# A change to a kernel

A Trainium2 kernel in raw Bass. Each change is traced through the code before it is run; then its result is given, and at the end why.

## The inputs

From the reference program:

~~~python
kernel_name = 'mk_cond_resid_d2_seqx_r4_4d42ba'
~~~

The reference program's inputs, by name, type and shape:

~~~text
x: float32 [32, 256, 256]
cond_1024: float32 [32, 256]
L0_cond_base_up: float32 [256, 256]
L0_cond_base_down: float32 [256, 256]
L0_cond_ln_gamma: float32 [256]
L0_cond_ln_beta: float32 [256]
L0_cond_W1: float32 [256, 256]
L0_cond_bias1: float32 [256]
L0_cond_W2: float32 [256, 8192]
L0_cond_bias2: float32 [8192]
L1_cond_W: float32 [256, 512]
L1_cond_b: float32 [256]
L1_cond_alpha: float32 [256]
~~~

## The kernel

This version passes the check below.

~~~python
from contextlib import ExitStack
import concourse.bass as bass
from concourse import mybir
F32 = mybir.dt.float32
BF16 = mybir.dt.bfloat16
F16 = mybir.dt.float16
F32R = mybir.dt.float32r
ACT = mybir.ActivationFunctionType
ALU = mybir.AluOpType
AX = mybir.AxisListType
P = 128
EPS = 1e-5
GATE_BESIDE = {9: ((0, 1, "lh0"),), 10: ((0, 1, "lh1"),), 11: ((1, 1, "lh0"),), 12: ((1, 1, "lh1"),),
               13: ((0, 1, "hl0"),), 14: ((0, 1, "hl1"), (1, 1, "hl"), (0, 0, "hh")),
               15: ((0, 0, "lh"), (0, 0, "hl"), (1, 0, "hh"), (1, 0, "lh"), (1, 0, "hl"))}
GATE_ALONE = {9: ((0, 1, "lh"), (1, 1, "lh")), 10: ((0, 1, "hl"),), 11: ((1, 1, "hl"), (0, 0, "hh")),
              12: ((1, 0, "hh"), (0, 0, "lh")), 13: ((1, 0, "lh"), (0, 0, "hl")), 14: ((1, 0, "hl"),)}
WARM_UP = 20
VARIANCE = 6
def build(nc, x, cond, base_up, base_down, gamma, beta, W1, bias1, W2, bias2, W, b, alpha, out):
    B, T, D = x.shape
    C = D // P
    R = W2.shape[1] // (4 * D)
    TB = 512 // B
    NBLK = T // TB
    TOK = B * TB
    BG = P // R
    G = B // BG
    HALF = TOK // 2
    TILE_B = P // TB
    TILES = TOK // P
    assert C == 2 and G == 2 and TILES == 4 and NBLK % 2 == 0 and NBLK >= 6
    with ExitStack() as ctx:
        def sb(name, shape, dt=F32):
            return ctx.enter_context(nc.sbuf_tensor(name, shape, dt))
        def bank(name):
            return ctx.enter_context(nc.psum_tensor(name, [P, 512], F32))
        def sem(name):
            return ctx.enter_context(nc.semaphore(name))
        pre_gate = [[bank(f"pre_gate{p}{m}") for m in range(C)] for p in range(2)]
        mlp = [bank(f"mlp{m}") for m in range(C)]
        spare = bank("spare")
        turn = bank("turn")
        ident = sb("ident", [P, P])
        mask = sb("mask", [P, TILE_B, TB])
        w_nat = sb("w_nat", [P, C, 2 * D])
        wT = sb("wT", [P, 2 * C, D])
        wh_rest = sb("wh_rest", [P, C, D])
        wh_part = sb("wh_part", [P, 3, C, D], BF16)
        down = sb("down", [P, C, D])
        up_nat = sb("up_nat", [P, C, D])
        upT = sb("upT", [P, C, D])
        down_hi, down_lo = (sb(f"down_{w}", [P, C, D], F32R) for w in ("hi", "lo"))
        up_hi, up_lo = (sb(f"up_{w}", [P, C, D], F32R) for w in ("hi", "lo"))
        wz_hi, wz_lo = (sb(f"wz_{w}", [P, C, D], F32R) for w in ("hi", "lo"))
        ones_bf = sb("ones_bf", [P, TOK], BF16)
        b_rows = sb("b_rows", [P, D])
        b_rest = sb("b_rest", [P, D])
        b_hi = sb("b_hi", [P, D], BF16)
        b_mid = sb("b_mid", [P, D], BF16)
        b_part = sb("b_part", [P, D], BF16)
        w1 = sb("w1", [P, C, D])
        w2 = sb("w2", [P, 2, 2, C, 4, P * R // 2])
        biasT = sb("biasT", [P, 4, C, R])
        w_all = sb("w_all", [P, 2, P * R])
        adapt = sb("adapt", [P, 4, C, B, R])
        a1T = sb("a1T", [P, G, D])
        b2T = sb("b2T", [P, G, D])
        cond_sb = sb("cond_sb", [B, D])
        cond_sq = sb("cond_sq", [B, D])
        cond_n = sb("cond_n", [B, D])
        stat = sb("stat", [B, 8])
        cols = sb("cols", [P, 4, C])
        leak_col = sb("leak_col", [P, C])
        condT = sb("condT", [P, C, B])
        cT = sb("cT", [P, C, B])
        hidT0 = sb("hidT0", [P, C, B])
        x_nat = sb("x_nat", [P, 2, TILES, D])
        xT = sb("xT", [P, 2, C, TOK])
        u_sb = sb("u_sb", [P, G, 2, P])
        v_sb = sb("v_sb", [P, G, 2, P])
        x_hi, x_lo = (sb(f"x_{w}", [P, C, TOK], F32R) for w in ("hi", "lo"))
        hid = sb("hid", [P, C, TOK])
        hid_hi, hid_lo = (sb(f"hid_{w}", [P, C, TOK], F32R) for w in ("hi", "lo"))
        z_hi, z_lo = (sb(f"z_{w}", [P, C, TB, B], F32R) for w in ("hi", "lo"))
        zp = sb("zp", [P, 2, C, TB, B, 2])
        h_all = sb("h_all", [P, 2, C, TB, B])
        yT = w2[:, 0, 0, 0, :, :].rearrange("p g n -> p (g n)").rearrange("p (a c t) -> p a c t", a=2, c=C)
        y_nat = w2[:, 0, 0, 1, :, :].rearrange("p g n -> p (g n)").rearrange("p (a q d) -> p a q d", a=2, q=TILES)
        gl = sb("gl", [P, C, B, 2])
        pre = [sb("pre0", [P, B, 2]), spare[:, 0:2 * B].rearrange("p (b j) -> p b j", j=2)]
        h_hi = sb("h_hi", [P, C, B], F16)
        h_lo = sb("h_lo", [P, C, B], F16)
        s_small, s_b, s_w, s_base, s_w1, s_bias2, s_x0 = (sem(n) for n in (
            "small_landed", "b_landed", "w_landed", "base_landed", "w1_landed", "bias2_landed", "cond_landed"))
        s_w2 = [[sem(f"w2_landed{j}{k}") for k in range(C)] for j in range(4)]
        s_zero = sem("zeroed")
        s_parts = sem("weight_parts_ready")
        s_ident, s_mask = sem("ident_ready"), sem("mask_ready")
        s_dve, s_act = sem("dve_chain"), sem("act_chain")
        s_prep_pe, s_prep_ev = sem("prep_matmul"), sem("prep_evacuated")
        s_wgen, s_wcopy = sem("adapters_made"), sem("adapters_copied")
        s_wturn, s_adapt = sem("adapters_turned"), sem("adapters_ready")
        s_rows_ps, s_rows = sem("adapter_rows_turned"), sem("adapter_rows_ready")
        s_pairs = sem("pairs_cleared")
        s_normed, s_cond = sem("conditioning_normed"), sem("conditioning_ready")
        s_hid0 = sem("adapter_hidden_ready")
        x_landed = [sem(f"x_landed{p}") for p in range(2)]
        y_stored = [sem(f"y_stored{p}") for p in range(2)]
        x_turned, x_copied = sem("x_turned"), sem("x_copied")
        y_turned, y_copied = sem("y_turned"), sem("y_copied")
        u_made, u_masked = sem("u_made"), sem("u_masked")
        v_made, v_masked = sem("v_made"), sem("v_masked")
        mid_made, hid_made = sem("mid_made"), sem("hid_made")
        mlp_made, z_made = sem("mlp_made"), sem("z_made")
        y_made = sem("y_made")
        x_hi_made, x_lo_made = sem("x_hi_made"), sem("x_lo_made")
        hid_hi_made, hid_lo_made = sem("hid_hi_made"), sem("hid_lo_made")
        z_hi_made, z_lo_made = sem("z_hi_made"), sem("z_lo_made")
        gate_in, gate_out = sem("gate_in"), sem("gate_out")
        pre_made = sem("pre_made")
        hi_made, h_made, lo_made = sem("hi_made"), sem("h_made"), sem("lo_made")
        leaked = sem("leaked")
        def wait(eng, s, value):
            if not isinstance(value, int) or value > 0:
                eng.wait_ge(s, value)
        def landed(n, p):
            return 8 * TILES * (n - p) + 16 * TILES
        def each_block(eng, body, peeled=2):
            for n in (0, 1):
                body(n, n, 0, n + 2 < NBLK, True, n >= 1)
            with eng.Fori(1, (NBLK - peeled) // 2) as i:
                for p in range(2):
                    body(2 * i + p, p, i, True, True, True)
            for n in range(NBLK - peeled, NBLK):
                body(n, n % 2, n // 2, n + 2 < NBLK, n + 1 < NBLK, True)
        block = ctx.enter_context(nc.Block())
        @block.sync
        def _(sp):
            def load_x(n, p):
                for q in range(TILES):
                    sp.dma_start(x_nat[:, p, q, :],
                                  x[q * TILE_B:(q + 1) * TILE_B, bass.ds(n * TB, TB), :]
                                  ).then_inc(x_landed[p], 16)
            def store_y(n, p, half):
                for q in (2 * half, 2 * half + 1):
                    sp.dma_start(out[q * TILE_B:(q + 1) * TILE_B, bass.ds(n * TB, TB), :],
                                 y_nat[:, p, q, :]).then_inc(y_stored[p], 16)
            def load_w2(stage, piece):
                view = W2.rearrange("(k p) (t g j n) -> k t j p g n", p=P, t=2, g=4, j=2)
                for k in range(C):
                    sp.dma_start(w2[:, stage, piece, k, :, :], view[k, 1 - stage, piece]
                                 ).then_inc(s_w2[2 * stage + piece][k], 16)
            sp.dma_start(cond_sb[:, :], cond).then_inc(s_x0, 16)
            load_x(0, 0)
            for i, v in enumerate((gamma, beta, bias1, alpha)):
                sp.dma_start(cols[:, i, :], v.rearrange("(c p) -> p c", p=P),
                             allow_slow_non_contiguous=True).then_inc(s_small, 16)
            load_x(1, 1)
            load_w2(0, 0)
            load_w2(0, 1)
            load_w2(1, 0)
            load_w2(1, 1)
            def body(n, p, i, front, mid, back):
                if not isinstance(n, int) or n + 3 < NBLK:
                    sp.wait_ge(x_turned, 2 * (n + 2))
                    load_x(n + 3, 1 - p)
                if back:
                    for half in range(2):
                        wait(sp, y_copied, 4 * (n - 1) + 2 * half + 2)
                        store_y(n - 1, 1 - p, half)
            sp.wait_ge(x_turned, 2)
            load_x(2, 0)
            each_block(sp, body, peeled=4)
            for half in range(2):
                sp.wait_ge(y_copied, 4 * (NBLK - 1) + 2 * half + 2)
                store_y(NBLK - 1, (NBLK - 1) % 2, half)
            for p in range(2):
                sp.wait_ge(y_stored[p], 16 * TILES * NBLK // 2)
        @block.gpsimd
        def _(pool):
            pool.memset(ident[:, :], 0.0).then_inc(s_ident, 1)
            pool.wait_ge(s_ident, 1)
            pool.affine_select(out=ident[:, :], in_=ident[:, :], compare_op=ALU.not_equal, fill=1.0,
                               base=0, pattern=[[-1, P]], channel_multiplier=1).then_inc(s_ident, 1)
            pool.dma_start(w_nat[:, :, :], W.rearrange("(c p) n -> p c n", p=P)).then_inc(s_w, 16)
            pool.dma_start(up_nat[:, :, :], base_up.rearrange("(c p) n -> p c n", p=P)).then_inc(s_base, 16)
            pool.dma_start(down[:, :, :], base_down.rearrange("(c p) n -> p c n", p=P)).then_inc(s_base, 16)
            pool.dma_start(w1[:, :, :], W1.rearrange("(c p) n -> p c n", p=P)).then_inc(s_w1, 16)
            pool.memset(mask[:, :, :], 1.0).then_inc(s_mask, 1)
            pool.wait_ge(s_mask, 1)
            for rows in (slice(0, P // 2), slice(P // 2, P)):
                pool.affine_select(out=mask[rows], in_=mask[rows], compare_op=ALU.is_ge, fill=0.0,
                                   base=0, pattern=[[-R, TILE_B], [0, TB]], channel_multiplier=1).then_inc(s_mask, 1)
            pool.wait_ge(s_mask, 3)
            for rows in (slice(0, P // 2), slice(P // 2, P)):
                pool.affine_select(out=mask[rows], in_=mask[rows], compare_op=ALU.is_ge, fill=0.0,
                                   base=R - 1, pattern=[[R, TILE_B], [0, TB]], channel_multiplier=-1).then_inc(s_mask, 1)
            pool.wait_ge(s_mask, 5)
            pool.memset(zp[:, :, :, :, :, 0].rearrange("p a c s b -> p (a c s b)"), 0.0).then_inc(s_pairs, 1)
        @block.tensor
        def _(pe):
            def turn_x(n, p, half):
                if half == 0:
                    pe.wait_ge(x_landed[p], landed(n, p))
                    wait(pe, x_copied, 4 * n)
                    wait(pe, x_hi_made, 4 * (n - 2))
                    wait(pe, y_copied, 4 * (n - 3))
                else:
                    pe.wait_ge(x_copied, 4 * n + 2)
                    wait(pe, x_hi_made, 4 * (n - 2) + 2 if not isinstance(n, int) or n >= 2 else 0)
                for c in range(C):
                    for q in range(2):
                        mm = pe.transpose(turn[:, (2 * c + q) * P:(2 * c + q + 1) * P],
                                          x_nat[:, p, 2 * half + q, c * P:(c + 1) * P], ident[:, :])
                mm.then_inc(x_turned, 1)
            def turn_y(n, p, half):
                pe.wait_ge(y_made, 4 * n + 2 * half + 2)
                if half == 0:
                    pe.wait_ge(x_copied, 4 * min(n + 4, NBLK) if isinstance(n, int) else 4 * (n + 4))
                    pe.wait_ge(x_hi_made, 4 * min(n + 2, NBLK - 2) if isinstance(n, int) else 4 * (n + 2))
                else:
                    pe.wait_ge(y_copied, 4 * n + 2)
                for q in range(2):
                    for c in range(C):
                        t0 = (2 * half + q) * P
                        mm = pe.transpose(turn[:, (2 * q + c) * P:(2 * q + c + 1) * P],
                                          yT[:, p, c, t0:t0 + P], ident[:, :])
                mm.then_inc(y_turned, 1)
            def project(q, src, g, made, bnk):
                for k in range(C):
                    for j in range(2):
                        t0, b0 = (2 * g + j) * P, (2 * g + j) * TILE_B
                        mm = pe.matmul(bnk[j * P // 2:(j + 1) * P // 2, g * P:(g + 1) * P],
                                       adapt[:, q, k, b0:b0 + TILE_B, :]
                                       .rearrange("p b r -> p (b r)"),
                                       src[:, k, t0:t0 + P], start=(k == 0), stop=(k == C - 1))
                if g == G - 1:
                    mm.then_inc(made, 1)
            def project_x(n, p, g, bnk=mlp[1]):
                if g == 0:
                    pe.wait_ge(x_copied, 4 * (n + 1))
                    if bnk is not spare:
                        pe.wait_ge(z_made, 4 * (n - 1) + 2)
                project(2, xT[:, p, :, :], g, u_made, bnk)
            def project_hid(n, g, bnk=mlp[0]):
                if g == 0:
                    pe.wait_ge(hid_made, 4 * (n + 1))
                    wait(pe, hid_hi_made, 4 * (n - 1) + 2 if bnk is not spare else 0)
                project(1, hid[:, :, :], g, v_made, bnk)
            def product(out_cols, weights, src, m, k, start=False, stop=False):
                return pe.matmul(out_cols, weights[:, k, m * P:(m + 1) * P], src, start=start, stop=stop,
                                 skip_group_check=True)
            def down_base_f32(p, m, k, bank):
                product(bank[:, :], down, xT[:, p, k, :], m, k, start=(k == 0))
            def up_base_f32(m, k):
                product(mlp[m][:, :], upT, hid[:, k, :], m, k, start=(k == 0))
            def parts_product(bank, w_hi, w_lo, src_hi, src_lo, m, k, part, opens):
                half = slice(0, TOK) if len(part) == 2 else slice(int(part[2]) * HALF, (int(part[2]) + 1) * HALF)
                product(bank[:, half], w_lo if part[:2] == "lh" else w_hi,
                        (src_lo if part[:2] == "hl" else src_hi)[:, half], m, k,
                        start=(opens and k == 0 and part in ("hh", "hh0")))
            def down_base(n, m, k, parts):
                for part in parts:
                    if part == "hh":
                        pe.wait_ge(x_hi_made, 4 * (n - 1))
                        if k == 0 and m == 0:
                            pe.wait_ge(z_made, 4 * n)
                        if k == 0 and m == 1:
                            pe.wait_ge(u_masked, 4 * (n + 1))
                    if part[:2] == "hl":
                        pe.wait_ge(x_lo_made, 4 * (n - 1))
                    parts_product(mlp[m], down_hi, down_lo, x_hi[:, k, :], x_lo[:, k, :], m, k, part, True)
            def up_base(n, m, k, parts):
                for part in parts:
                    if part == "hh" and k == 0:
                        pe.wait_ge(hid_hi_made, 4 * n)
                        if m == 0:
                            pe.wait_ge(v_masked, 4 * (n + 1))
                    if part[:2] == "hl":
                        pe.wait_ge(hid_lo_made, 4 * (n - 1) + 2 * (k + 1))
                    parts_product(mlp[m], up_hi, up_lo, hid_hi[:, k, :], hid_lo[:, k, :], m, k, part, True)
            def down_adapter(n, m, groups=(0, 1), banks=mlp):
                pe.wait_ge(u_masked, 4 * (n + 1))
                for g in groups:
                    mm = pe.matmul(banks[m][:, g * HALF:(g + 1) * HALF], b2T[:, g, m * P:(m + 1) * P],
                                   u_sb[:, g, :, :].rearrange("p j t -> p (j t)"), start=False, stop=(g == G - 1), skip_group_check=True)
                if G - 1 in groups:
                    mm.then_inc(mid_made, 1)
            def up_adapter(n, m, groups=(0, 1)):
                pe.wait_ge(v_masked, 4 * (n + 1))
                for g in groups:
                    mm = pe.matmul(mlp[m][:, g * HALF:(g + 1) * HALF], a1T[:, g, m * P:(m + 1) * P],
                                   v_sb[:, g, :, :].rearrange("p j t -> p (j t)"), start=False, stop=(g == G - 1), skip_group_check=True)
                if G - 1 in groups:
                    mm.then_inc(mlp_made, 1)
            def gate_bias(n, p, m):
                wait(pe, gate_out, 2 * TB * (n - 1))
                pe.matmul(pre_gate[p][m][:, :], b_part[:, m * P:(m + 1) * P], ones_bf[:, :],
                          start=True, stop=False, skip_group_check=True)
            def gate_z_f32(m, k, half, stop=False):
                pe.wait_ge(z_made, 4 - 2 * k)
                steps = slice(half * TB // 2, (half + 1) * TB // 2)
                return product(pre_gate[0][m][:, half * HALF:(half + 1) * HALF], wT[:, C:2 * C, :],
                               zp[:, 0, k, steps, :, 1].rearrange("p s b -> p (s b)"), m, k, stop=stop)
            def gate_z(n, p, m, k, parts):
                for part in parts:
                    if part[:2] == "hl":
                        pe.wait_ge(z_lo_made, 4 * n - 2 * k)
                    else:
                        pe.wait_ge(z_hi_made, 4 * n - 2 * k)
                    parts_product(pre_gate[p][m], wz_hi, wz_lo,
                                  z_hi[:, k, :, :].rearrange("p s b -> p (s b)"),
                                  z_lo[:, k, :, :].rearrange("p s b -> p (s b)"), m, k, part, False)
            def side_work(s, n, p, front, mid, back):
                q = 1 - p
                if front and s == 0:
                    turn_x(n + 2, p, 0)
                if front and s == 3:
                    turn_x(n + 2, p, 1)
                if mid and s == 0:
                    project_hid(n + 1, 0)
                if mid and s == 1:
                    project_hid(n + 1, 1)
                    up_base(n + 1, 1, 0, ("hh", "lh"))
                if mid and s == 2:
                    up_base(n + 1, 1, 0, ("hl",))
                    up_base(n + 1, 1, 1, ("hh", "lh", "hl0"))
                    gate_bias(n + 1, q, 0)
                if mid and s == 3:
                    up_base(n + 1, 1, 1, ("hl1",))
                    up_base(n + 1, 0, 0, ("hh", "lh"))
                if mid and s == 4:
                    up_adapter(n + 1, 1)
                    up_base(n + 1, 0, 0, ("hl0",))
                if mid and s == 5:
                    up_base(n + 1, 0, 0, ("hl1",))
                    up_base(n + 1, 0, 1, ("hh", "lh", "hl"))
                    gate_bias(n + 1, q, 1)
                if mid and s == 6:
                    up_adapter(n + 1, 0)
                if front and s == 7:
                    project_x(n + 2, p, 0)
                if back and s == 7:
                    turn_y(n - 1, q, 0)
                if front and s == 8:
                    project_x(n + 2, p, 1)
                if mid and s == 8:
                    gate_z(n + 1, q, 0, 1, ("hh",))
                    gate_z(n + 1, q, 1, 1, ("hh",))
                if front and s == 9:
                    down_base(n + 2, 0, 0, ("hh", "lh", "hl"))
                    down_base(n + 2, 0, 1, ("hh",))
                if front and s == 10:
                    down_base(n + 2, 0, 1, ("lh", "hl"))
                if back and s == 10:
                    turn_y(n - 1, q, 1)
                if front and s == 11:
                    down_base(n + 2, 1, 0, ("hh", "lh", "hl"))
                    down_base(n + 2, 1, 1, ("hh",))
                if front and s == 12:
                    down_adapter(n + 2, 0)
                if front and s == 13:
                    down_base(n + 2, 1, 1, ("lh", "hl"))
                    down_adapter(n + 2, 1, (0,))
                if front and s == 14:
                    down_adapter(n + 2, 1, (1,))
                if mid:
                    for m, k, part in (GATE_BESIDE if front else GATE_ALONE).get(s, ()):
                        gate_z(n + 1, q, m, k, (part,))
                if not back and s in (0, 1, 2, 3):
                    pe.wait_ge(gate_out, 2 * s + s % 2 + 1)
                    gate_z_f32(s % 2, s // 2, 1)
            def step(n, p, s):
                if not (isinstance(n, int) and n == 0 and s == 0):
                    done = 2 * (TB * n + s) - 2
                    for k in range(C):
                        pe.wait_ge(hi_made, done + k + 1)
                        for m in range(C):
                            for w in range(3):
                                pe.matmul(pre_gate[p][m][:, s * B:(s + 1) * B],
                                          wh_part[:, w, k, m * P:(m + 1) * P], h_hi[:, k, :],
                                          start=False, stop=False, skip_group_check=True)
                    for k in range(C):
                        pe.wait_ge(lo_made, done + k + 1)
                        for m in range(C):
                            for w in range(2):
                                mm = pe.matmul(pre_gate[p][m][:, s * B:(s + 1) * B],
                                               wh_part[:, w, k, m * P:(m + 1) * P], h_lo[:, k, :],
                                               start=False, stop=(k == C - 1 and w == 1),
                                               skip_group_check=True)
                            if k == C - 1:
                                mm.then_inc(gate_in, 1)
            def turned(dst, src, n_in=P):
                pe.transpose(dst, src, ident[0:n_in, 0:n_in]).then_inc(s_prep_pe, 1)
            pe.wait_ge(s_ident, 2)
            for _ in range(WARM_UP):
                pe.transpose(mlp[0][:, 0:P], ident[:, :], ident[:, :])
            pe.wait_ge(s_w, 16)
            for i in range(2 * C):
                for j in range(C):
                    c0 = ((i % 2) * C + j) * P
                    mm = pe.transpose(pre_gate[0][i // 2][:, c0:c0 + P],
                                      w_nat[:, j, i * P:(i + 1) * P], ident[:, :])
                if i % 2:
                    mm.then_inc(s_prep_pe, 1)
            pe.wait_ge(s_base, 32)
            for i in range(C):
                for j in range(C):
                    mm = pe.transpose(spare[:, (i * C + j) * P:(i * C + j + 1) * P],
                                      up_nat[:, j, i * P:(i + 1) * P], ident[:, :])
            mm.then_inc(s_prep_pe, 1)
            turn_x(0, 0, 0)
            pe.wait_ge(s_normed, 1)
            for c in range(C):
                turned(pre_gate[1][0][:, c * B:(c + 1) * B], cond_sb[:, c * P:(c + 1) * P], B)
            for c in range(C):
                turned(pre_gate[1][0][:, (C + c) * B:(C + c + 1) * B],
                       cond_n[:, c * P:(c + 1) * P], B)
            turn_x(0, 0, 1)
            pe.wait_ge(s_w1, 16)
            pe.wait_ge(s_cond, 1)
            for m in range(C):
                for k in range(C):
                    mm = pe.matmul(pre_gate[1][1][:, m * B:(m + 1) * B], w1[:, k, m * P:(m + 1) * P],
                                   cT[:, k, :], start=(k == 0), stop=(k == C - 1))
            mm.then_inc(s_prep_pe, 1)
            def make_adapters(stage, piece):
                for k in range(C):
                    pe.wait_ge(s_w2[2 * stage + piece][k], 16)
                    for g in range(4):
                        mm = pe.matmul(pre_gate[0][piece][g * B:(g + 1) * B, :], hidT0[:, k, :],
                                       w2[:, stage, piece, k, g, :],
                                       start=(k == 0), stop=(k == C - 1), tile_position=(0, g * B))
                mm.then_inc(s_wgen, 1)
            def turn_adapters(stage, banks):
                pe.wait_ge(s_wcopy, 2 * (stage + 1))
                if stage == 1:
                    pe.wait_ge(u_masked, 8)
                wv = w_all[:, stage, :].rearrange("p (d r) -> p d r", r=R)
                for rh in range(2):
                    for r in range(4):
                        mm = pe.transpose(banks[rh][:, r * P:(r + 1) * P], wv[:, :, 4 * rh + r], ident[:, :])
                    mm.then_inc(s_wturn, 1)
            def turn_rows(stage, q, bnk):
                pe.wait_ge(s_adapt, 2 * (stage + 1))
                for g in range(G):
                    for c in range(C):
                        c0 = (g * C + c) * P
                        mm = pe.transpose(bnk[:, c0:c0 + P],
                                          adapt[:, q, c, g * BG:(g + 1) * BG, :].rearrange("p b r -> p (b r)"),
                                          ident[:, :])
                mm.then_inc(s_rows_ps, 1)
            pe.wait_ge(x_copied, 4)
            for m in range(C):
                for k in range(C):
                    down_base_f32(0, m, k, mlp[m])
            pe.wait_ge(s_prep_ev, 3)
            pe.wait_ge(s_hid0, 1)
            turn_x(1, 1, 0)
            make_adapters(0, 0)
            turn_x(1, 1, 1)
            pe.wait_ge(x_copied, 8)
            for k in range(C):
                down_base_f32(1, 0, k, pre_gate[1][0])
            make_adapters(0, 1)
            down_base_f32(1, 1, 0, pre_gate[1][1])
            turn_adapters(0, (turn, spare))
            down_base_f32(1, 1, 1, pre_gate[1][1])
            turn_rows(0, 3, pre_gate[0][0])
            for g in range(G):
                project_x(0, 0, g, spare)
            pe.wait_ge(s_rows, 1)
            for m in range(C):
                down_adapter(0, m)
            for g in range(G):
                project_x(1, 1, g, spare)
            make_adapters(1, 0)
            make_adapters(1, 1)
            pe.wait_ge(hid_made, 4)
            for k in range(C):
                up_base_f32(0, k)
            turn_adapters(1, (turn, spare))
            for k in range(C):
                up_base_f32(1, k)
            pe.wait_ge(s_adapt, 4)
            for g in range(G):
                project_hid(0, g, spare)
            turn_rows(1, 0, pre_gate[0][1])
            for m in range(C):
                down_adapter(1, m, banks=pre_gate[1])
            pe.wait_ge(s_rows, 2)
            for m in (1, 0):
                up_adapter(0, m)
            for m in range(C):
                gate_bias(0, 0, m)
            for m in range(C):
                for k in range(C):
                    pe.matmul(pre_gate[0][m][:, 0:B], wT[:, k, m * P:(m + 1) * P], condT[:, k, :],
                              start=False, stop=False, skip_group_check=True)
            for k in (1, 0):
                for m in range(C):
                    mm = gate_z_f32(m, k, 0, stop=(k == 0))
                    if k == 0:
                        mm.then_inc(gate_in, 1)
            def body(n, p, i, front, mid, back):
                for s in range(TB):
                    step(n, p, s)
                    side_work(s, n, p, front, mid, back)
            pe.wait_ge(s_parts, 3)
            each_block(nc.tensor, body)
            turn_y(NBLK - 1, (NBLK - 1) % 2, 0)
            turn_y(NBLK - 1, (NBLK - 1) % 2, 1)
        @block.scalar
        def _(act):
            def copy_x(n, p, half, c):
                if c == 0:
                    act.wait_ge(x_turned, 2 * n + half + 1)
                    wait(act, z_made, 4 * (n - 1))
                act.activation(xT[:, p, c, half * HALF:(half + 1) * HALF],
                               turn[:, c * HALF:(c + 1) * HALF], ACT.Copy).then_inc(x_copied, 1)
            def copy_x_hi(n, half, c):
                if half == 0 and c == 0:
                    wait(act, mid_made, 2 * n if not isinstance(n, int) or n > 2 else 0)
                act.activation(x_hi[:, c, half * HALF:(half + 1) * HALF],
                               turn[:, c * HALF:(c + 1) * HALF], ACT.Copy).then_inc(x_hi_made, 1)
            def gelu_hi_piece(n, m, half, banks=mlp):
                c0 = half * HALF
                act.activation(hid_hi[:, m, c0:c0 + HALF], banks[m][:, c0:c0 + HALF],
                               ACT.Gelu).then_inc(hid_hi_made, 1)
            def z_hi_piece(n, p, m, g):
                act.wait_ge(z_made, 4 * n + 2 * (1 - m) + g + 1)
                bs = slice(g * BG, (g + 1) * BG)
                act.activation(z_hi[:, m, :, bs], zp[:, p, m, :, bs, 1], ACT.Copy).then_inc(z_hi_made, 1)
            def copy_y(n, p, half, q):
                if q == 0:
                    act.wait_ge(y_turned, 2 * n + half + 1)
                    if half == 0:
                        wait(act, y_stored[p], 8 * TILES * (n - p))
                act.activation(y_nat[:, p, 2 * half + q, :], turn[:, q * D:(q + 1) * D],
                               ACT.Copy).then_inc(y_copied, 1)
            def gelu_piece(n, m, half, banks=mlp):
                if half == 0:
                    act.wait_ge(mid_made, 2 * n + m + 1)
                c0 = half * HALF
                act.activation(hid[:, m, c0:c0 + HALF], banks[m][:, c0:c0 + HALF],
                               ACT.Gelu).then_inc(hid_made, 1)
            def step(n, p, s):
                t2 = 2 * (TB * n + s)
                for c in range(C):
                    act.wait_ge(gate_in, t2 + c + 1)
                    act.activation(gl[:, c, :, 0], pre_gate[p][c][:, s * B:(s + 1) * B],
                                   ACT.Tanh, scale=0.5).then_inc(gate_out, 1)
                for c in range(C):
                    act.wait_ge(pre_made, t2 + c + 1)
                    act.activation(h_hi[:, c, :], pre[c][:, :, 1], ACT.Tanh).then_inc(hi_made, 1)
                    act.activation(h_all[:, p, c, s, :], pre[c][:, :, 1], ACT.Tanh).then_inc(h_made, 1)
            def side_work(s, n, p, front, mid, back):
                q = 1 - p
                for i in range(2):
                    if mid and back and s == 0:
                        gelu_hi_piece(n + 1, 1, i)
                    if front and s in (1, 4):
                        copy_x(n + 2, p, s // 4, i)
                    if front and s in (2, 5):
                        copy_x_hi(n + 2, s // 5, i)
                    if mid and s in (7, 9):
                        z_hi_piece(n + 1, q, 1 - s // 9, i)
                    if back and s in (8, 11):
                        copy_y(n - 1, q, s // 11, i)
                    if front and s in (13, 15):
                        gelu_piece(n + 2, s // 15, i)
                    if front and s == 14:
                        gelu_hi_piece(n + 2, 0, i)
            act.wait_ge(s_zero, 1)
            for i in range(3):
                nc.scalar.dma_start(b_rows[32 * i:32 * i + 1, :],
                                    b.rearrange("(a d) -> a d", a=1)).then_inc(s_b, 16)
            nc.scalar.dma_start(biasT[:, :, :, :], bias2.rearrange("(q c p r) -> p q c r", q=4, c=C, p=P)
                                ).then_inc(s_bias2, 16)
            act.wait_ge(s_dve, VARIANCE)
            act.activation(stat[:, 3:4], stat[:, 2:3], ACT.Sqrt).then_inc(s_act, 1)
            for c in range(C):
                copy_x(0, 0, 0, c)
            for c in range(C):
                copy_x(0, 0, 1, c)
            act.wait_ge(s_prep_pe, 8)
            act.wait_ge(s_small, 16 * 4)
            for m in range(C):
                last = act.activation(hidT0[:, m, :], pre_gate[1][1][:, m * B:(m + 1) * B], ACT.Gelu,
                                      bias=cols[:, 2, m:m + 1])
            last.then_inc(s_hid0, 1)
            def copy_adapters(stage):
                act.wait_ge(s_wgen, 2 * stage + 1)
                act.activation(w_all[:, stage, 0:512], pre_gate[0][0][:, :], ACT.Copy).then_inc(s_wcopy, 1)
            for c in range(C):
                copy_x(1, 1, 0, c)
            copy_adapters(0)
            for c in range(C):
                copy_x(1, 1, 1, c)
            for m in range(C):
                for half in range(2):
                    gelu_piece(0, m, half)
            copy_adapters(1)
            act.wait_ge(s_rows_ps, 2)
            act.activation(a1T[:, :, :].rearrange("p g n -> p (g n)"), pre_gate[0][1][:, :],
                           ACT.Copy).then_inc(s_rows, 1)
            act.wait_ge(v_made, 1)
            act.wait_ge(mid_made, 4)
            for m in range(C):
                for half in range(2):
                    gelu_piece(1, m, half, pre_gate[1])
                    gelu_hi_piece(1, m, half, pre_gate[1])
            def body(n, p, i, front, mid, back):
                wait(act, y_made, 4 * (n - 1))
                for s in range(TB):
                    step(n, p, s)
                    side_work(s, n, p, front, mid, back)
            each_block(nc.scalar, body)
            for half in range(2):
                for q in range(2):
                    copy_y(NBLK - 1, (NBLK - 1) % 2, half, q)
        @block.vector
        def _(dve):
            def mask_piece(n, made, masked, dst, bnk, g, j):
                if g == 0 and j == 0:
                    dve.wait_ge(made, n + 1)
                rows = slice(j * P // 2, (j + 1) * P // 2)
                dve.tensor_tensor(dst[rows, g, j, :], bnk[rows, g * P:(g + 1) * P],
                                  mask[rows, :, :].rearrange("p b s -> p (b s)"), ALU.mult).then_inc(masked, 1)
            def y_piece(n, p, g, c):
                if g == 0 and c == 0:
                    dve.wait_ge(h_made, 2 * TB * (n + 1))
                    wait(dve, y_turned, 2 * (n - 1))
                bs = slice(g * BG, (g + 1) * BG)
                dve.scalar_tensor_tensor(
                    yT[:, p, c, g * HALF:(g + 1) * HALF].rearrange("p (b s) -> p b s", b=BG),
                    zp[:, p, c, :, bs, 1].rearrange("p s b -> p b s"), 2.0,
                    h_all[:, p, c, :, bs].rearrange("p s b -> p b s"), ALU.mult, ALU.add).then_inc(y_made, 1)
            def z_piece(n, p, m, g):
                if g == 0:
                    dve.wait_ge(mlp_made, 2 * n + 2 - m)
                    if m == 1:
                        wait(dve, y_made, 4 * (n - 1))
                c0 = g * HALF
                dve.scalar_tensor_tensor(
                    zp[:, p, m, :, g * BG:(g + 1) * BG, 1].rearrange("p s b -> p b s"),
                    mlp[m][:, c0:c0 + HALF].rearrange("p (b s) -> p b s", b=BG), 0.5,
                    xT[:, p, m, c0:c0 + HALF].rearrange("p (b s) -> p b s", b=BG),
                    ALU.mult, ALU.add).then_inc(z_made, 1)
            def lo_part(dst, full, hi, made):
                dve.tensor_tensor(dst, full, hi.bitcast(F32), ALU.subtract).then_inc(made, 1)
            def x_lo_piece(n, p, half, c):
                dve.wait_ge(x_hi_made, 4 * (n - 2) + 2 * half + c + 1)
                cols_ = slice(half * HALF, (half + 1) * HALF)
                lo_part(x_lo[:, c, cols_], xT[:, p, c, cols_], x_hi[:, c, cols_], x_lo_made)
            def hid_lo_piece(n, m, half):
                dve.wait_ge(hid_hi_made, 4 * (n - 1) + 2 * m + half + 1)
                cols_ = slice(half * HALF, (half + 1) * HALF)
                lo_part(hid_lo[:, m, cols_], hid[:, m, cols_], hid_hi[:, m, cols_], hid_lo_made)
            def z_lo_piece(n, p, m, g):
                dve.wait_ge(z_hi_made, 4 * (n - 1) + 2 * (1 - m) + g + 1)
                bs = slice(g * BG, (g + 1) * BG)
                lo_part(z_lo[:, m, :, bs], zp[:, p, m, :, bs, 1], z_hi[:, m, :, bs], z_lo_made)
            def leak_h(c, state, p, s):
                dve.scalar_tensor_tensor(gl[:, c, :, 1], state, leak_col[:, c:c + 1],
                                         zp[:, p, c, s, :, 1], ALU.mult, ALU.add).then_inc(leaked, 1)
            def step(n, p, s, front, mid, back):
                t = TB * n + s
                for c in range(C):
                    dve.wait_ge(gate_out, 2 * t + c + 1)
                    dve.wait_ge(leaked, 2 * t + c + 1)
                    dve.tensor_tensor_scan(pre[c][:, :, :].rearrange("p b j -> p (b j)"),
                                           zp[:, p, c, s, :, :].rearrange("p b j -> p (b j)"),
                                           gl[:, c, :, :].rearrange("p b j -> p (b j)"),
                                           0.0, ALU.mult, ALU.add).then_inc(pre_made, 1)
                side_work(s, n, p, front, mid, back)
                for c in range(C):
                    dve.wait_ge(h_made, 2 * t + c + 1)
                    dve.tensor_tensor(h_lo[:, c, :], h_all[:, p, c, s, :], h_hi[:, c, :],
                                      ALU.subtract).then_inc(lo_made, 1)
                if not (isinstance(n, int) and t == T - 1):
                    if s == TB - 1:
                        dve.wait_ge(z_made, 4 * (n + 2))
                    for c in range(C):
                        leak_h(c, h_all[:, p, c, s, :], *((p, s + 1) if s < TB - 1 else (1 - p, 0)))
            def side_work(s, n, p, front, mid, back):
                q = 1 - p
                if back and s == 0:
                    y_piece(n - 1, q, 0, 0)
                if mid and s == 1:
                    hid_lo_piece(n + 1, 1, 0)
                if mid and s == 2:
                    for j in range(2):
                        mask_piece(n + 1, v_made, v_masked, v_sb, mlp[0], 0, j)
                if back and s in (3, 4):
                    y_piece(n - 1, q, 1, s - 3)
                if mid and s in (5, 6):
                    z_piece(n + 1, q, 1, s - 5)
                if mid and s == 7:
                    z_piece(n + 1, q, 0, 0)
                if mid and s == 8:
                    z_lo_piece(n + 1, q, 1, 0)
                if front and s == 9:
                    for j in range(2):
                        mask_piece(n + 2, u_made, u_masked, u_sb, mlp[1], 0, j)
                if mid and s in (11, 12):
                    z_lo_piece(n + 1, q, 0, s - 11)
                if front and s == 15:
                    hid_lo_piece(n + 2, 0, 0)
            def late_side_work(s, n, p, front, mid, back):
                q = 1 - p
                if back and s == 0:
                    y_piece(n - 1, q, 0, 1)
                if mid and s == 1:
                    hid_lo_piece(n + 1, 1, 1)
                if mid and s == 2:
                    for j in range(2):
                        mask_piece(n + 1, v_made, v_masked, v_sb, mlp[0], 1, j)
                if front and s in (3, 4):
                    x_lo_piece(n + 2, p, 0, s - 3)
                if front and s in (5, 6):
                    x_lo_piece(n + 2, p, 1, s - 5)
                if mid and s == 7:
                    z_piece(n + 1, q, 0, 1)
                if mid and s == 8:
                    z_lo_piece(n + 1, q, 1, 1)
                if front and s == 9:
                    for j in range(2):
                        mask_piece(n + 2, u_made, u_masked, u_sb, mlp[1], 1, j)
                if front and s == 15:
                    hid_lo_piece(n + 2, 0, 1)
            chain = [0]
            def link(ins):
                chain[0] += 1
                ins.then_inc(s_dve, 1)
                dve.wait_ge(s_dve, chain[0])
            dve.memset(b_rows[:, :], 0.0).then_inc(s_zero, 1)
            dve.wait_ge(s_x0, 16)
            link(dve.tensor_reduce(stat[:, 0:1], cond_sb[:, :], AX.X, ALU.add))
            link(dve.tensor_scalar(stat[:, 1:2], stat[:, 0:1], 1.0 / D, None, ALU.mult))
            link(dve.tensor_scalar(cond_n[:, :], cond_sb[:, :], stat[:, 1:2], None, ALU.subtract))
            link(dve.tensor_tensor(cond_sq[:, :], cond_n[:, :], cond_n[:, :], ALU.mult))
            link(dve.tensor_reduce(stat[:, 5:6], cond_sq[:, :], AX.X, ALU.add))
            link(dve.tensor_scalar(stat[:, 2:3], stat[:, 5:6], 1.0 / D, EPS, ALU.mult, ALU.add))
            dve.wait_ge(s_act, 1)
            link(dve.reciprocal(stat[:, 4:5], stat[:, 3:4]))
            dve.tensor_scalar(cond_n[:, :], cond_n[:, :], stat[:, 4:5], None, ALU.mult).then_inc(s_normed, 1)
            dve.wait_ge(s_prep_pe, 2)
            dve.tensor_copy(wT[:, 0:C, :].rearrange("p c n -> p (c n)"), pre_gate[0][0][:, :]).then_inc(s_prep_ev, 1)
            dve.tensor_scalar(wT[:, C:2 * C, :].rearrange("p c n -> p (c n)"), pre_gate[0][1][:, :], 2.0, None,
                              ALU.mult).then_inc(s_prep_ev, 1)
            dve.wait_ge(s_prep_pe, 3)
            dve.tensor_copy(upT[:, :, :].rearrange("p c n -> p (c n)"), spare[:, :]).then_inc(s_prep_ev, 1)
            dve.wait_ge(s_small, 16 * 4)
            dve.wait_ge(s_prep_pe, 7)
            dve.tensor_copy(condT[:, :, :].rearrange("p c b -> p (c b)"), pre_gate[1][0][:, 0:C * B])
            for c in range(C):
                last = dve.tensor_scalar(cT[:, c, :], pre_gate[1][0][:, (C + c) * B:(C + c + 1) * B],
                                         cols[:, 0, c:c + 1], cols[:, 1, c:c + 1], ALU.mult, ALU.add)
            last.then_inc(s_cond, 1)
            link(dve.memset(ones_bf[:, :], 1.0))
            link(dve.memset(u_sb[:, :, :, :].rearrange("p g j t -> p (g j t)"), 0.0))
            link(dve.memset(v_sb[:, :, :, :].rearrange("p g j t -> p (g j t)"), 0.0))
            link(dve.tensor_scalar(leak_col[:, :], cols[:, 3, :], -1.0, 1.0, ALU.mult, ALU.add))
            link(dve.tensor_copy(wh_part[:, 0, :, :], wT[:, 0:C, :]))
            link(dve.tensor_tensor(wh_rest[:, :, :], wT[:, 0:C, :], wh_part[:, 0, :, :], ALU.subtract))
            link(dve.tensor_copy(wh_part[:, 1, :, :], wh_rest[:, :, :]))
            link(dve.tensor_tensor(wh_part[:, 2, :, :], wh_rest[:, :, :], wh_part[:, 1, :, :], ALU.subtract))
            dve.wait_ge(s_b, 16 * 3)
            link(dve.memset(b_part[:, :], 0.0))
            link(dve.tensor_copy(b_hi[:, :], b_rows[:, :]))
            link(dve.tensor_tensor(b_rest[:, :], b_rows[:, :], b_hi[:, :], ALU.subtract))
            link(dve.tensor_copy(b_mid[:, :], b_rest[:, :]))
            link(dve.tensor_copy(b_part[0:1, :], b_hi[0:1, :]))
            link(dve.tensor_copy(b_part[32:33, :], b_mid[32:33, :]))
            link(dve.tensor_tensor(b_part[64:65, :], b_rest[64:65, :], b_mid[64:65, :], ALU.subtract))
            dve.wait_ge(s_base, 32)
            dve.wait_ge(s_prep_ev, 3)
            for hi, lo, full in ((down_hi, down_lo, down[:, :, :]), (up_hi, up_lo, upT[:, :, :]),
                                 (wz_hi, wz_lo, wT[:, C:2 * C, :])):
                link(dve.tensor_copy(hi[:, :, :], full))
                dve.tensor_tensor(lo[:, :, :], full, hi[:, :, :].bitcast(F32), ALU.subtract).then_inc(s_parts, 1)
            def copy_adapters(stage):
                dve.wait_ge(s_wgen, 2 * stage + 2)
                dve.tensor_copy(w_all[:, stage, 512:1024], pre_gate[0][1][:, :]).then_inc(s_wcopy, 1)
            def add_bias2(stage, banks):
                q0 = 2 - 2 * stage
                for rh in range(2):
                    dve.wait_ge(s_wturn, 2 * stage + rh + 1)
                    r0 = 4 * rh
                    dve.tensor_tensor(
                        adapt[:, q0:q0 + 2, :, :, r0:r0 + 4].rearrange("p q c b r -> p (q c) b r"),
                        banks[rh][:, :].rearrange("p (r e b) -> p e b r", r=4, b=B),
                        biasT[:, q0:q0 + 2, :, r0:r0 + 4].rearrange("p q c (o r) -> p (q c) o r", o=1)
                        .broadcast_to([P, 2 * C, B, 4]), ALU.add).then_inc(s_adapt, 1)
            copy_adapters(0)
            dve.wait_ge(s_bias2, 16)
            add_bias2(0, (turn, spare))
            dve.wait_ge(s_rows_ps, 1)
            dve.tensor_copy(b2T[:, :, :].rearrange("p g n -> p (g n)"), pre_gate[0][0][:, :]).then_inc(s_rows, 1)
            dve.wait_ge(s_mask, 5)
            for n in range(2):
                for g in range(G):
                    for j in range(2):
                        mask_piece(n, u_made, u_masked, u_sb, spare, g, j)
            copy_adapters(1)
            add_bias2(1, (turn, spare))
            for g in range(G):
                for j in range(2):
                    mask_piece(0, v_made, v_masked, v_sb, spare, g, j)
            for m in (1, 0):
                for g in range(G):
                    z_piece(0, 0, m, g)
            for half in range(2):
                hid_lo_piece(1, 0, half)
            dve.wait_ge(s_pairs, 1)
            dve.wait_ge(z_made, 4)
            for c in range(C):
                leak_h(c, condT[:, c, :], 0, 0)
            def body(n, p, i, front, mid, back):
                for s in range(TB):
                    step(n, p, s, front, mid, back)
                    late_side_work(s, n, p, front, mid, back)
            each_block(nc.vector, body)
            for g in range(G):
                for c in range(C):
                    y_piece(NBLK - 1, (NBLK - 1) % 2, g, c)
_INS = ["x", "cond_1024", "L0_cond_base_up", "L0_cond_base_down", "L0_cond_ln_gamma", "L0_cond_ln_beta",
        "L0_cond_W1", "L0_cond_bias1", "L0_cond_W2", "L0_cond_bias2", "L1_cond_W", "L1_cond_b",
        "L1_cond_alpha"]
def kernel(**inputs):
    import numpy as np
    import concourse.bacc as bacc
    from concourse.bass_utils import run_bass_kernel_spmd
    nc = bacc.Bacc("TRN2", target_bir_lowering=False, num_devices=1)
    arrays, args = {}, []
    for name in _INS:
        a = np.ascontiguousarray(inputs[name])
        arrays[f"in_{name}"] = a
        args.append(nc.dram_tensor(f"in_{name}", a.shape, mybir.dt.from_np(a.dtype), kind="ExternalInput").ap())
    shape = inputs["x"].shape
    args.append(nc.dram_tensor("out_0", shape, F32, kind="ExternalOutput").ap())
    build(nc, *args)
    r = run_bass_kernel_spmd(nc, [arrays], core_ids=[0])
    return r.results[0]["out_0"]
~~~

## The check

Each version is built for the chip and then run in the instruction-level simulator with its race detector on. The run must end, and the outputs must be finite and agree with the reference within bounds. A version can fail by a data race, a semaphore race, a deadlock, NaN or inf, wrong values, a read of memory that it has not written, or a refusal by the build. The simulator fills memory that was never written with NaN and refuses most reads of bytes that still belong to an earlier tile. The race detector takes semaphore waits and drains, with what follows from them, as order. Queue order serves between TensorE's matmuls and transposes, except in the row-tile case below; on another engine it does not order a compute instruction's write after an earlier compute instruction's read, whatever the distance. It also counts as data races, when nothing orders them, two engines on one PSUM bank and 32-partition quadrant, reads included; two matmuls from different row tiles of one tiling mode into one bank and quadrant; and two Pool instructions in which different Q7 cores both read or both write the same 16 partitions, the cores being counted from each operand's start partition. A wait on an engine's compute instruction covers its earlier compute instructions. Most reads of SBUF or PSUM bytes last written under another tensor's name are refused, padding included.

## Change 1, to the kernel above

~~~diff
--- before.py
+++ after.py
@@ -29,6 +29,7 @@
     HALF = TOK // 2
     TILE_B = P // TB
     TILES = TOK // P
+    EARLY = 3 * TB // 4 - 1
     assert C == 2 and G == 2 and TILES == 4 and NBLK % 2 == 0 and NBLK >= 6
     with ExitStack() as ctx:
         def sb(name, shape, dt=F32):
@@ -114,6 +115,7 @@
         mid_made, hid_made = sem("mid_made"), sem("hid_made")
         mlp_made, z_made = sem("mlp_made"), sem("z_made")
         y_made = sem("y_made")
+        last_copied = sem("last_copied")
         x_hi_made, x_lo_made = sem("x_hi_made"), sem("x_lo_made")
         hid_hi_made, hid_lo_made = sem("hid_hi_made"), sem("hid_lo_made")
         z_hi_made, z_lo_made = sem("z_hi_made"), sem("z_lo_made")
@@ -172,9 +174,10 @@
             sp.wait_ge(x_turned, 2)
             load_x(2, 0)
             each_block(sp, body, peeled=4)
-            for half in range(2):
-                sp.wait_ge(y_copied, 4 * (NBLK - 1) + 2 * half + 2)
-                store_y(NBLK - 1, (NBLK - 1) % 2, half)
+            sp.wait_ge(y_copied, 4 * (NBLK - 1) + 2)
+            store_y(NBLK - 1, (NBLK - 1) % 2, 0)
+            sp.wait_ge(last_copied, 2)
+            store_y(NBLK - 1, (NBLK - 1) % 2, 1)
             for p in range(2):
                 sp.wait_ge(y_stored[p], 16 * TILES * NBLK // 2)
         @block.gpsimd
@@ -214,17 +217,17 @@
                         mm = pe.transpose(turn[:, (2 * c + q) * P:(2 * c + q + 1) * P],
                                           x_nat[:, p, 2 * half + q, c * P:(c + 1) * P], ident[:, :])
                 mm.then_inc(x_turned, 1)
-            def turn_y(n, p, half):
+            def turn_y(n, p, half, bnk=turn):
                 pe.wait_ge(y_made, 4 * n + 2 * half + 2)
                 if half == 0:
                     pe.wait_ge(x_copied, 4 * min(n + 4, NBLK) if isinstance(n, int) else 4 * (n + 4))
                     pe.wait_ge(x_hi_made, 4 * min(n + 2, NBLK - 2) if isinstance(n, int) else 4 * (n + 2))
-                else:
+                elif bnk is turn:
                     pe.wait_ge(y_copied, 4 * n + 2)
                 for q in range(2):
                     for c in range(C):
                         t0 = (2 * half + q) * P
-                        mm = pe.transpose(turn[:, (2 * q + c) * P:(2 * q + c + 1) * P],
+                        mm = pe.transpose(bnk[:, (2 * q + c) * P:(2 * q + c + 1) * P],
                                           yT[:, p, c, t0:t0 + P], ident[:, :])
                 mm.then_inc(y_turned, 1)
             def project(q, src, g, made, bnk):
@@ -510,7 +513,7 @@
             pe.wait_ge(s_parts, 3)
             each_block(nc.tensor, body)
             turn_y(NBLK - 1, (NBLK - 1) % 2, 0)
-            turn_y(NBLK - 1, (NBLK - 1) % 2, 1)
+            turn_y(NBLK - 1, (NBLK - 1) % 2, 1, mlp[0])
         @block.scalar
         def _(act):
             def copy_x(n, p, half, c):
@@ -617,9 +620,8 @@
                     step(n, p, s)
                     side_work(s, n, p, front, mid, back)
             each_block(nc.scalar, body)
-            for half in range(2):
-                for q in range(2):
-                    copy_y(NBLK - 1, (NBLK - 1) % 2, half, q)
+            for q in range(2):
+                copy_y(NBLK - 1, (NBLK - 1) % 2, 0, q)
         @block.vector
         def _(dve):
             def mask_piece(n, made, masked, dst, bnk, g, j):
@@ -628,15 +630,17 @@
                 rows = slice(j * P // 2, (j + 1) * P // 2)
                 dve.tensor_tensor(dst[rows, g, j, :], bnk[rows, g * P:(g + 1) * P],
                                   mask[rows, :, :].rearrange("p b s -> p (b s)"), ALU.mult).then_inc(masked, 1)
-            def y_piece(n, p, g, c):
+            def add_y(n, p, g, c, s0=0, s1=TB):
                 if g == 0 and c == 0:
-                    dve.wait_ge(h_made, 2 * TB * (n + 1))
+                    dve.wait_ge(h_made, 2 * (TB * n + s1))
                     wait(dve, y_turned, 2 * (n - 1))
                 bs = slice(g * BG, (g + 1) * BG)
-                dve.scalar_tensor_tensor(
-                    yT[:, p, c, g * HALF:(g + 1) * HALF].rearrange("p (b s) -> p b s", b=BG),
-                    zp[:, p, c, :, bs, 1].rearrange("p s b -> p b s"), 2.0,
-                    h_all[:, p, c, :, bs].rearrange("p s b -> p b s"), ALU.mult, ALU.add).then_inc(y_made, 1)
+                return dve.scalar_tensor_tensor(
+                    yT[:, p, c, g * HALF:(g + 1) * HALF].rearrange("p (b s) -> p b s", b=BG)[:, :, s0:s1],
+                    zp[:, p, c, s0:s1, bs, 1].rearrange("p s b -> p b s"), 2.0,
+                    h_all[:, p, c, s0:s1, bs].rearrange("p s b -> p b s"), ALU.mult, ALU.add)
+            def y_piece(n, p, g, c):
+                add_y(n, p, g, c).then_inc(y_made, 1)
             def z_piece(n, p, m, g):
                 if g == 0:
                     dve.wait_ge(mlp_made, 2 * n + 2 - m)
@@ -710,6 +714,8 @@
                     hid_lo_piece(n + 2, 0, 0)
             def late_side_work(s, n, p, front, mid, back):
                 q = 1 - p
+                if not mid and s in (11, 12, 13, 14):
+                    add_y(n, p, (s - 11) // 2, s % 2 ^ 1, 0, EARLY)
                 if back and s == 0:
                     y_piece(n - 1, q, 0, 1)
                 if mid and s == 1:
@@ -823,9 +829,13 @@
                     step(n, p, s, front, mid, back)
                     late_side_work(s, n, p, front, mid, back)
             each_block(nc.vector, body)
+            last, p = NBLK - 1, (NBLK - 1) % 2
             for g in range(G):
                 for c in range(C):
-                    y_piece(NBLK - 1, (NBLK - 1) % 2, g, c)
+                    add_y(last, p, g, c, EARLY, TB).then_inc(y_made, 1)
+            dve.wait_ge(y_turned, 2 * NBLK)
+            for q in range(2):
+                dve.tensor_copy(y_nat[:, p, 2 + q, :], mlp[0][:, q * D:(q + 1) * D]).then_inc(last_copied, 1)
 _INS = ["x", "cond_1024", "L0_cond_base_up", "L0_cond_base_down", "L0_cond_ln_gamma", "L0_cond_ln_beta",
         "L0_cond_W1", "L0_cond_bias1", "L0_cond_W2", "L0_cond_bias2", "L1_cond_W", "L1_cond_b",
         "L1_cond_alpha"]
~~~

### Trace

1. The hunks in order.
   - `EARLY = 3 * TB // 4 - 1` is a new constant.
   - `last_copied` is a new semaphore.
   - SP tail: half 0 of the last block waits on `y_copied`; half 1 waits on `last_copied` 2.
   - `turn_y` gains `bnk`. The `y_copied` wait of half 1 stays only for `turn`, and the transposes write `bnk`.
   - PE tail: half 1 of the last block goes to `mlp[0]`.
   - ACT tail: only half 0 is copied.
   - DVE: `y_piece` is split into `add_y` with a step range `s0:s1`, touching `yT`, `zp`, `h_all`.
   - `late_side_work`: in the block without `mid`, s = 11 to 14 call `add_y` for steps 0 to EARLY, with no increment.
   - DVE tail: the rest of `add_y` with `y_made`, then a wait on `y_turned`, then two copies from `mlp[0]` into `y_nat[:, p, 2 + q, :]`.

2. Shapes. `w_all[:, stage, 512:1024]` fills P*R, so R = 8, BG = 16, and G = 2 gives B = 32. Then TB = 16, TOK = 512, HALF = 256, TILE_B = 8, TILES = 4, EARLY = 11. No new memory is allocated, and one semaphore is added to a few dozen, against the 256 on the core, of which some are reserved.

3. Early pieces, coverage. `not mid` holds only for n = NBLK-1. `(s - 11) // 2, s % 2 ^ 1` gives, for s = 11, 12, 13, 14: (0,0), (0,1), (1,0), (1,1). All four pieces cover steps 0 to 10, and the tail covers 11 to 15. The slices `[:, :, 0:11]` and `[:, :, 11:16]` are disjoint and together cover every column.

4. Are the inputs ready at s = 11? The wait is `h_made >= 2 * (16n + 11)`, which covers steps 0 to 10 for both c. `step` at s = 11 has already waited to `2 * (16n + 11) + 2`. ACT writes `h_all` at s = 12 and later in other columns. `zp` of the last block is covered by `dve.wait_ge(z_made, 4 * (n + 2))` at s = 15 of block NBLK-2, which is 4 * NBLK there. Inputs are ordered.

5. Does the early write of `yT[:, 1]` overtake PE reads of block NBLK-3? `wait(dve, y_turned, 2 * (n - 1))` with n = NBLK-1 demands 2(NBLK-2), the turns of blocks 0 to NBLK-3. Those are issued at s = 7 and 10 of block NBLK-2. During the last block PE turns block NBLK-2 from `yT[:, 0]`, the other half. This closes, and the value is already reachable, so no hang.

6. Counts of `y_made`. The early pieces do not increment; the tail adds four, as before. `turn_y` waits 4n+2 and 4n+4; each increment sits on a later DVE instruction than the early writes of the same group, so the wait covers them.

7. Is `mlp[0]` free for the last turn? Its last PE writes are `up_adapter(NBLK-1, 0)` in block NBLK-2, read by DVE in `z_piece(..., 0, g)` at s = 7. PE's wait on `y_made` 4n+4 covers all earlier DVE work. ACT last read it in `gelu_hi_piece(n + 2, 0, i)` in block NBLK-3, ahead of the `h_made` values DVE has waited for. Rows are all 128 partitions with fp32 transposes, so the bank is overwritten. ACT reads `turn` while DVE reads `mlp[0]`: different banks. Legal operands too, since VectorE may read PSUM and write SBUF.

8. Waits of the tail for progress. PE half 1 needs only `y_made`; DVE waits `y_turned` 2*NBLK, the full total; SP waits `last_copied` 2, incremented twice by DVE. SP's half 0 wait of 4(NBLK-1)+2 matches the two ACT copies that remain. No cycle, and each semaphore has one incrementing engine.

9. Who used `y_nat[:, p, 2 + q, :]` before, with p = 1? The slots were last filled for block NBLK-3 and read by `store_y(NBLK-3, 1, 1)`, whose DMAs increment `y_stored[1]`. Is the new DVE overwrite ordered after those reads?
   - In the old code, ACT's `wait(act, y_stored[p], 8 * TILES * (n - p))` in half 0 stood before both halves on the same engine.
   - With n = NBLK-1, p = 1 this value is 32(NBLK-2), which is 64 for each of the (NBLK-2)/2 earlier odd blocks, NBLK-3 included.
   - With NBLK = 6: 128, the stores of blocks 1 and 3.

10. Does DVE inherit that wait? Before the copies it waits only `y_turned` 2*NBLK. That increment comes from PE's turn of half 1, which waits `y_made` 4n+4, a DVE semaphore. The wait `y_copied` 4n+2, which would have carried ACT's store wait to PE, is skipped because `bnk` is `mlp[0]`. PE's half 0 turn waits `x_copied` and `x_hi_made`, raised by ACT long before.

11. Could an earlier ACT wait reach far enough? `copy_y(NBLK-2, 0, ...)` at s = 8 of the last block waits `y_stored[0]`, the other parity. `copy_y(NBLK-3, 1, ...)` waited `y_stored[1]` at 32(NBLK-4), covering stores only through block NBLK-5; for NBLK = 6 that is 64, block 1 alone. The stores of block 3 are covered only by ACT's final `copy_y`, which nothing on the path to DVE waits for. SP waits for `y_stored` only after issuing the final stores.

12. Does SP issue order help? The stores of block NBLK-3 are issued in SP's body for block NBLK-2, but issue is not completion. The Trainium skill's DMA page makes the full semaphore increment the ordering a kernel has. In time they are almost surely finished, yet no wait says so.

13. Forecast. The arithmetic, `yT` ranges, `mlp[0]` reuse and counts hold. The remaining fault is certain on any schedule as a missing order: the DVE `tensor_copy` into `y_nat[:, 1, 2:4, :]` against the store DMAs of block NBLK-3 reading the same bytes. The detector should report a write after an unordered read.

Verdict before the run: it fails with a data race (chance of passing: 4 in 100).

### Result

The version failed with a data race.

~~~text
RaceCondition: Single-core race (core 0)
WRITE(w2) without proper synchronization with prior op READ(w2) that updates y_stored1 to 432, but this WRITE only waited on y_stored1 >= 384. The prior op is SDMA packets on HWDGE queue of SP (qSPDynamicHW) engines 0,1,2,3,4,5,6,7 (#131 on engine 0).
Prior Instruction I-242 :  SP DMACopy wait:S[y_copied]>=56 out=[dt.float32@out_0_set+1101824:[[65536, 8], [256, 16], [1, 256]]] in=[dt.float32@w2_set+3584:[[16384, 128], [1, 1], [1, 256]]] queue=qSPDynamicHW mode=Copy oob_is_err=True cce_op=AluOpType.bypass single_packet=False ant_dge_precooked=False  update:S[y_stored1]+=16
Current Instruction I-7023 : DVE TensorCopy wait:S[y_turned]>=32 out=[dt.float32@w2_set+3584:[[16384, 128], [1, 256]]] in=[dt.float32@mlp0_set:[[512, 128], [1, 256]]]  update:S[last_copied]++1
~~~

## Trying a fix

Steps 10 and 11 found it: I-7023, the DVE copy, inherits only `y_stored1 >= 384`, while store I-242, reading the same `w2` bytes, raises it to 432. DVE needs its own wait for 448, placed before the copies, where it delays neither the turns nor ACT.

~~~diff
--- before.py
+++ after.py
@@ -835,4 +835,5 @@
                     add_y(last, p, g, c, EARLY, TB).then_inc(y_made, 1)
             dve.wait_ge(y_turned, 2 * NBLK)
+            dve.wait_ge(y_stored[p], 8 * TILES * (last - p))
             for q in range(2):
                 dve.tensor_copy(y_nat[:, p, 2 + q, :], mlp[0][:, q * D:(q + 1) * D]).then_inc(last_copied, 1)
~~~

With `y_turned` 32, NBLK is 16, so the new wait is 32 * 14 = 448, every odd block's stores through block 13. It is reachable without the last block. The last block's increments come after it: half 0 follows ACT's identical wait through `y_copied`, half 1 follows DVE's wait through `last_copied`. No semaphore race or cycle should appear; the remaining risk is a second fault in the early `add_y` pieces or in `mlp[0]`. Chance of passing: 94 in 100.

The patched version passed the check.

The run confirms that one DVE wait closes the reported race and that no other fault shows; the patched version was not run on a chip. The patch cures the fault and keeps every part of the change. "DVE needs its own wait for 448" is too strong: an inherited one would serve, such as a DVE wait for `y_copied` 4 * (NBLK - 1) + 1, raised after ACT's store wait. Nor do all of the last block's increments come after the new wait: those of half 0 are not ordered after DVE's wait, but through ACT's identical wait they are ordered after the increments that it counts, and that is enough.

## Why change 1 failed

The deciding rule is the Trainium skill's DMA page: the ordering a kernel author has is the completion semaphore, so neither issue order nor elapsed time orders a compute engine's write after a DMA's read.

Before the change ACT wrote these bytes itself, after `wait(act, y_stored[p], 8 * TILES * (n - p))`. The change moved the writer to DVE, whose order reached back only to ACT's wait for the preceding odd block, carried through `h_made`.

A chip lacks the order too and could store overwritten data. Those stores are issued about a block earlier, so corruption is likely rare; this was not run.

The trace in hindsight. The forecast was right. Steps 9 to 11 decided it. At NBLK 16 their formulas give the 384 that DVE inherits and the 448 that it lacks, and I-242, the third of block 13's four stores, raises the count to 432; NBLK 6 in steps 9 and 11 was an illustration. The result bears step 12 out: a store issued by SP about a block earlier still counts as unordered. The patched version keeps the early pieces, the `mlp[0]` turn and the counts that steps 3 to 8 closed.

To carry over. When a copy into a DMA-stored buffer moves to another engine, check that the new engine itself waits, or inherits a wait, for the completion count of the last stores from those slots, especially if the change also drops a cross-engine wait that carried it.
